# Spectral token attention, spectral mixer and recurrent feed-forward block with normalisations

A Trainium2 kernel in raw Bass, and a series of changes to it. Each change is traced through the code, then its result is given.

The kernel keeps tokens, Fourier modes and weights in large on-chip buffers and runs one hand-written program per engine. PE performs the Fourier transforms, transposes and mixing as matmuls into eight PSUM banks. ACT and DVE empty those banks, often on alternate turns through `empty`, while Pool does elementwise products and the residual add. Square roots go through a handshake in which DVE raises `root_of` and ACT answers with `root`. Named semaphores order the engines, both for data and for the right to touch a PSUM bank.

## The inputs

The reference program's inputs, by name, type and shape:

~~~text
x: float32 [4, 32, 128, 128]
L0_conv_key_w: float32 [1, 16, 16, 9, 2]
L0_conv_key_skip_w: float32 [1, 16]
L0_conv_key_skip_b: float32 [16]
L0_conv_query_w: float32 [1, 16, 16, 9, 2]
L0_conv_query_skip_w: float32 [1, 16]
L0_conv_query_skip_b: float32 [16]
L0_conv_value_w: float32 [1, 16, 16, 9, 2]
L0_conv_value_skip_w: float32 [1, 16]
L0_conv_value_skip_b: float32 [16]
L0_conv_proj_w: float32 [16, 1, 32, 17, 2]
L0_conv_proj_skip_w: float32 [16, 1]
L0_conv_proj_skip_b: float32 [1]
L0_conv_norm1_g: float32 [1]
L0_conv_norm1_b: float32 [1]
L0_conv_attn_norm_g: float32 [1]
L0_conv_attn_norm_b: float32 [1]
L0_conv_norm2_g: float32 [1]
L0_conv_norm2_b: float32 [1]
L0_conv_mixer_w1: float32 [1, 1, 32, 17, 2]
L0_conv_mixer_skip_w1: float32 [1, 1]
L0_conv_mixer_skip_b1: float32 [1]
L0_conv_mixer_norm_g1: float32 [1]
L0_conv_mixer_norm_b1: float32 [1]
L0_conv_mixer_w2: float32 [1, 1, 32, 17, 2]
L0_conv_mixer_skip_w2: float32 [1, 1]
L0_conv_mixer_skip_b2: float32 [1]
L0_conv_mixer_norm_g2: float32 [1]
L0_conv_mixer_norm_b2: float32 [1]
L0_conv_mixer_out_g: float32 [1]
L0_conv_mixer_out_b: float32 [1]
L0_ffn_W: float32 [128, 128]
L0_ffn_V: float32 [128, 128]
L0_ffn_gamma: float32 [128]
L0_ffn_beta: float32 [128]
~~~

## The kernel

This version passes the check below. Parts that the changes do not touch are left out, as marked.

~~~python
from contextlib import ExitStack
import numpy as np
import concourse.bass as bass
from concourse import mybir
F32 = mybir.dt.float32
I32 = mybir.dt.int32
ALU = mybir.AluOpType
ACT = mybir.ActivationFunctionType
AX = mybir.AxisListType
NT, H, W = 128, 128, 128
NB, TB = 4, 32
NH, HG = 16, 4
MH, MW = 32, 16
MODES = MW * 2 * MH
LH, LW = 16, 8
NF = 65
PIX = H * W
LN_C_EPS, EPS = 1e-6, 1e-5
XC = 8
XR = H // XC
LN_DVE = 6
G4 = NT // 4
STEPS, BURN = 32, 10
Q = H // STEPS
CHUNKS = TB * Q
TOL = 1e-6
FUNCS = [("c", 0), ("c", 32)] + [("c", k) for k in range(1, 32)] + [("s", k) for k in range(1, 33)]
COS = {k: i for i, (f, k) in enumerate(FUNCS) if f == "c"}
SIN = {k: i for i, (f, k) in enumerate(FUNCS) if f == "s"}
SCALARS = ["norm1_g", "attn_norm_g", "attn_norm_b", "norm2_g", "norm2_b", "mixer_norm_g1",
           "mixer_norm_b1", "mixer_norm_g2", "mixer_out_g", "mixer_out_b", "mixer_skip_w1",
           "mixer_skip_b1", "mixer_skip_w2"]
ROW_AT = {n: (i, 1) for i, n in enumerate(SCALARS)}
for _i, _n in enumerate(["query_skip_w", "key_skip_w", "value_skip_w", "proj_skip_w"]):
    ROW_AT[_n] = (len(SCALARS) + NH * _i, NH)
ROW_W = len(SCALARS) + 4 * NH
ROW_AT["mixer_w1"] = (ROW_W, MH * 17 * 2)
ROW_AT["mixer_w2"] = (ROW_W + MH * 17 * 2, MH * 17 * 2)
ROW_N = ROW_W + 2 * MH * 17 * 2
def constants():
    n = np.arange(128)
    def func(f, k):
        a = 2 * np.pi * n * k / 128
        return np.cos(a) if f == "c" else np.sin(a)
    basis = np.stack([func(f, k) for f, k in FUNCS], 1) / 128
    g = np.zeros((128, 64))
    for k in range(32):
        g[:, k] = func("c", k) * (1 if k == 0 else 2 ** 0.5)
    for k in range(1, 32):
        g[:, 31 + k] = func("s", k) * 2 ** 0.5
    g = g * 8 / 128
    gram = np.concatenate([g, g * 2 ** 0.5], 1)
    edge = np.stack([func("c", 32), func("s", 32)], 1) * 8 / 128 * 2 ** 0.5
    h = np.concatenate([np.arange(16), np.arange(-16, 0)])
    ah = 2 * np.pi * np.outer(n, h) / 128
    ch, sh = np.cos(ah), np.sin(ah)
    row_modes = np.concatenate([ch, -sh, -sh, -ch], 1) / 128
    aw = 2 * np.pi * np.outer(n, np.arange(17)) / 128
    cw, sw = np.cos(aw), np.sin(aw)
    col_modes = np.concatenate([cw, -sw, -sw, -cw, sw, cw], 1) / 128
    basis17 = np.concatenate([cw, sw[:, 1:]], 1) / 128
    fr = np.zeros((128, 128))
    fr[:64] = np.concatenate([ch.T, -sh.T], 0)
    block = np.zeros((128, 512))
    for j in range(4):
        block[32 * j:32 * j + 16, 128 * j:128 * j + 128] = 2 * cw.T[1:17]
        block[32 * j + 16:32 * j + 32, 128 * j:128 * j + 128] = 2 * sw.T[1:17]
    at, out, x = {}, [], 0
    for name, p in (("ident", np.eye(128)), ("basis", basis), ("gram", gram), ("edge", edge),
                    ("row_modes", row_modes), ("col_modes", col_modes), ("basis17", basis17),
                    ("fr", fr), ("block", block), ("ones", np.ones((128, 128)))):
        at[name] = (x, p.shape[1])
        out.append(p)
        x += p.shape[1]
    return np.concatenate(out, 1).astype(np.float32), at
CONST, CONST_AT = constants()
def metaformer(nc, t, out):
# ... lines 78 to 81 left out
    with ctx:
        def sb(name, shape, dt=F32):
            return ctx.enter_context(nc.sbuf_tensor(name, shape, dt))
        def sem(name):
            return ctx.enter_context(nc.semaphore(name))
        PS = ctx.enter_context(nc.psum_tensor("PS", [128, 8, 512], F32))
        CST = sb("CST", [128, CONST.shape[1]])
        def const(name):
            a, n = CONST_AT[name]
            return CST[:, a:a + n]
# ... lines 92 to 97 left out
        SML = sb("SML", [128, 2624])
        FLAG = sb("FLAG", [1, 1], I32)
        def flat(a):
            n = 1
            for k in a.shape:
                n *= k
            names = "abcde"[:len(a.shape)]
            v = a.rearrange(" ".join(names) + " -> (" + " ".join(names) + ")") if len(names) > 1 else a
            return v.unsqueeze(0)
# ... lines 107 to 124 left out
        xlow_t = BIG2[:, 14532:14788].rearrange("m (r t) -> m r t", r=2)
        cbd = BIG2[:, 14788:14916]
        cf = BIG2[:, 14916:15044]
        k1x = BIG2[:, 15044:15172]
        c32 = BIG2[:, 15172:15204]
        g_c = BIG2[:, 15204:15236]
        sel_x = BIG2[:, 15272:15784].rearrange("t (b p) -> t b p", b=NB)
        sel_w = BIG2[0:NH, 15784:16296].rearrange("n (g p) -> n g p", g=4)
        sq_dump = BIG2[:, 12288:13312]
        smax = BIG2[:, 15236:15252]
        ssum = BIG2[:, 15252:15268]
        row1 = BIG3[0:1, 0:ROW_N]
        row_var = BIG3[:, 2816:2944]
        vr = BIG3[:, 2944:3072]
        p1 = BIG3[:, 0:NF * NT].rearrange("h (f t) -> h f t", t=NT)
        wcp = BIG3[0:NH, 8320:8320 + 1088 + 3 * 288 + 2]
        w_proj = wcp[:, 0:1088].rearrange("n (h w r) -> n h w r", h=MH, r=2)
        w_val = wcp[:, 1088:1376].rearrange("n (h w r) -> n h w r", h=LH, r=2)
# ... lines 143 to 152 left out
        PRM = BIG3[:, 12544:12544 + ROW_N]
# ... lines 154 to 198 left out
        def s(name):
            if name not in scn:
                scn[name] = len(scn)
                assert len(scn) <= 64
            return sc[:, scn[name]:scn[name] + 1]
        def prm(name):
            a, n = ROW_AT[name]
            return PRM[:, a:a + n]
        def modes(a):
            return a.rearrange("t (w r h) -> t w r h", r=2, h=MH)
# ... lines 209 to 211 left out
        def S(name):
            if name not in sems:
                sems[name] = sem(name)
            return sems[name]
        def bank(k):
            return PS[:, k, :]
        cx_ps = PS[:, 0:2, :].rearrange("t a n -> t (a n)")
# ... lines 219 to 223 left out
        def emptied(e, name, n):
            if (n + 1) // 2:
                e.wait_ge(S(name + "_act"), (n + 1) // 2)
            if n // 2:
                e.wait_ge(S(name + "_dve"), n // 2)
        def empty(e, name, n0, n1, move):
            act = e is scalar_engine
            for n in range(n0, n1):
                if (n % 2 == 0) == act:
                    e.wait_ge(S(name + "_filled"), n + 1)
                    move(e, n).then_inc(S(name + ("_act" if act else "_dve")), 1)
        def copy(e, o, i):
            return e.activation(o, i, ACT.Copy) if e is scalar_engine else e.tensor_copy(o, i)
        def move_col(e, n):
            return copy(e, x_w[:, 4 * n:4 * n + 4, :].rearrange("w h t -> w (h t)"), bank(n % 4))
        def move_p1(e, n):
            k = P1_N[n]
            return copy(e, p1[:, :, 7 * n:7 * n + k],
                        PS[:, n % 4, 0:NF * k].rearrange("h (t f) -> h f t", f=NF))
        def move_rx(e, n):
            return copy(e, rx[:, 4 * n:4 * n + 4, :].rearrange("f j t -> f (j t)"), bank(n % 4))
        def move_zt(base):
            return lambda e, n: copy(e, zt[:, :, 4 * n:4 * n + 4],
                                     PS[0:64, base + n % 4, :].rearrange("k (p t) -> k t p", p=4))
        def move_ta(ta, base):
            return lambda e, n: copy(e, ta[:, 4 * n:4 * n + 4, :].rearrange("k g n -> k (g n)"),
                                     bank(base + n % 4))
        def move_p2(e, n):
            k = P2_N[n]
            return copy(e, p2[:, :, 15 * n:15 * n + k],
                        PS[:, 4 + n % 4, 0:33 * k].rearrange("w (t f) -> w f t", f=33))
        def move_lnw(e, n):
            return copy(e, ln_w[:, n % 2, :, :].rearrange("w t h -> w (t h)"), bank(n % 2))
# ... lines 257 to 277 left out
        def _(sp):
            sp.dma_start(CST[:, :], t["const"]).then_inc(S("const_in"), 16)
            for c in range(XC):
                r = slice(XR * c, XR * c + XR)
                sp.dma_start(x_t[:, r, :], x_tok[:, r, :]).then_inc(S(f"x_in{c}"), 16)
            sp.wait_ge(S("y_filled"), 1)
            for g in range(G4):
                if g >= 3:
                    sp.wait_ge(S("xa"), g - 2)
                sp.dma_start(stage[:, g % 3, :, :],
                             x_row[:, 4 * g:4 * g + 4, :]).then_inc(S(f"stage_in{g % 3}"), 16)
            for g in range(G4):
                sp.wait_ge(S("result"), g + 1)
                sp.dma_start(out_row[:, 4 * g:4 * g + 4, :],
                             a0[:, 4 * g:4 * g + 4, :]).then_inc(S("stored"), 16)
            sp.wait_ge(S("stored"), 16 * G4)
        SMALL_IN = 10
        @block.gpsimd
        def _(pool):
            seq = [0]
            def link(ins):
                seq[0] += 1
                ins.then_inc(S("pool_seq"), 1)
                pool.wait_ge(S("pool_seq"), seq[0])
            pool.wait_ge(S("w_in"), 16 * SMALL_IN)
            wv, ps = wcp[:, 1952:1953], wcp[:, 1953:1954]
            lows = [slice(0, 8), slice(24, 32)]
# ... lines 305 to 308 left out
            def b(r, lo=None, w=MW):
                v = w_proj[:, :, 1:1 + w, r] if lo is None else w_proj[:, lo, 1:1 + w, r]
                return v.rearrange("n h w -> n w h")
            def a(r, k):
                return w_val[:, 8 * k:8 * k + 8, 1:9, r].rearrange("n h w -> n w h")
            for r in range(2):
                link(pool.tensor_scalar(wy[:, :, r, :], b(r), wv, None, ALU.mult))
            for k, lo in enumerate(lows):
# ... lines 317 to 322 left out
                for r in range(2):
                    o = wy[:, 0:LW, r, lo]
                    link(pool.tensor_scalar(tk, a(r, k), ps, None, ALU.mult))
                    link(pool.tensor_tensor(o, o, tk, ALU.add))
            pool.wait_ge(S("const_in"), 16)
            pool.wait_ge(S("p1_filled"), len(P1_N))
            for k in range(4):
                pool.tensor_copy(sel_x[:, k, :].rearrange("t (n s) -> t n s", n=HG),
# ... lines 331 to 333 left out
            last.then_inc(S("wy"), 1)
            pool.wait_ge(S("m_low"), 1)
            mb = mqk[:, 1, :].unsqueeze(2).to_broadcast([128, NH, NT])
            xb = [xlow_t[:, k, :].unsqueeze(1).to_broadcast([128, NH, NT]) for k in range(2)]
            pool.tensor_tensor(u_p, mb, xb[1], ALU.mult).then_inc(S("u_prod"), 1)
            pool.tensor_tensor(u_q, mb, xb[0], ALU.mult).then_inc(S("u_prod"), 1)
            for n in range(16):
                hg, bb = n // 4, n % 4
                if n == 0:
                    pool.wait_ge(S("rep"), 16)
                    pool.wait_ge(S("u_prod"), 2)
                    pool.wait_ge(S("cbd"), 1)
                if n >= 2:
                    pool.wait_ge(S("prod_used"), n - 1)
                pool.tensor_tensor(prod[:, n % 2, 1, :, 1, :], xrep[:, bb, :, 0, :], wr[:, hg, :, 1, :],
                                   ALU.mult).then_inc(S("prod_pool"), 1)
            pool.wait_ge(S("kap"), 1)
            for g in range(32):
                pool.wait_ge(S("a0"), g + 1)
                if g == 0:
                    pool.wait_ge(S("mix_filled"), 32)
                w = slice(4 * g, 4 * g + 4)
                pool.tensor_tensor(m1[:, :, w], a0[:, :, w], kap.unsqueeze(2).to_broadcast([128, NT, 4]),
                                   ALU.mult).then_inc(S("ka0"), 1)
            pool.wait_ge(S("ka0"), 32)
            for g in range(G4):
                pool.wait_ge(S(f"stage_in{g % 3}"), 16 * (g // 3 + 1))
                v = a0[:, 4 * g:4 * g + 4, :]
                pool.tensor_tensor(v, v, stage[:, g % 3, :, :], ALU.add).then_inc(S("xa"), 1)
        @block.tensor
        def _(pe):
            def mm(o, l, r, start=True, stop=True, **k):
                return pe.matmul(o, l, r, start=start, stop=stop, **k)
            def tr(o, i):
                n = i.partition_size() if callable(i.partition_size) else i.partition_size
                return pe.matmul(o, i, ident[0:n, 0:n], is_transpose=True, start=True, stop=True)
            pe.wait_ge(S("const_in"), 16)
            pe.wait_ge(S("row_in"), 16 * len(ROW_AT))
            for k in range(5):
                a, b = 512 * k, min(512 * k + 512, ROW_N)
                mm(PS[:, (4, 5, 6, 7, 0)[k], 0:b - a], ones[0:1, :], row1[:, a:b]).then_inc(S("prm_filled"), 1)
            pe.wait_ge(S("w_in"), 16 * SMALL_IN)
            pe.wait_ge(S("prm"), 5)
            pe.wait_ge(S("qk_c"), 1)
            for k in range(4):
# ... lines 379 to 381 left out
            def gram(n):
                emptied(pe, "col", n + 1)
                for h in range(4 * n, 4 * n + 4):
                    last = mm(PS[:, 7, 0:128], x_w[:, h, :], x_w[:, h, :], h == 0, h == H - 1)
                return last
# ... lines 387 to 407 left out
            for w in range(1, 17):
                o = PS[:, 4 + (w - 1) // 8, 64 * ((w - 1) % 8):64 * ((w - 1) % 8) + 64]
                mm(o, p1[:, COS[w], :], row_modes[:, 0:64], True, False)
                last = mm(o, p1[:, SIN[w], :], row_modes[:, 64:128], False, True)
            last.then_inc(S("modes_filled"), 1)
            for j in range(8):
                if j >= 4:
# ... lines 415 to 439 left out
            for n in range(16):
# ... lines 441 to 447 left out
                else:
# ... lines 449 to 451 left out
                    if n == 8:
                        pe.wait_ge(S("ts"), 1)
                mm(bank(n % 4), sel, r).then_inc(S("rep_filled"), 1)
                if n == 3:
                    pe.wait_ge(S("g_s"), 1)
# ... lines 457 to 467 left out
            last.then_inc(S("pt_filled"), 1)
            pe.wait_ge(S("cbd"), 1)
            tr(PS[:, 6, 0:128], cbd).then_inc(S("c_filled"), 1)
            pe.wait_ge(S("cft"), 1)
            tr(PS[:, 6, 128:256], cft)
# ... lines 473 to 478 left out
            for n in range(16):
# ... lines 480 to 488 left out
                last.then_inc(S("prod_used"), 1)
            mm(PS[0:1, 6, 0:1], ones[0:1, 0:1], ones[0:1, 0:1]).then_inc(S("y_filled"), 1)
            pe.wait_ge(S("dg"), 1)
            mm(PS[:, 6, 384:512], ones, dg).then_inc(S("bc_filled"), 1)
            pe.wait_ge(S("acft"), 1)
            for g in range(32):
                if g >= 4:
                    pe.wait_ge(S("a0"), g - 3)
                for w in range(4 * g, 4 * g + 4):
                    last = mm(PS[:, 4 + g % 4, 128 * (w % 4):128 * (w % 4) + 128], x_t[:, :, w], acft)
                last.then_inc(S("mix_filled"), 1)
                if g == 3:
                    pe.wait_ge(S("kap_dg"), 1)
                    mm(PS[:, 3, 0:128], ones, dg).then_inc(S("kap_filled"), 1)
            def inverse(i, z3, ta, zb, tb, b_free, consumed):
                for n in range(8):
                    if n >= 4:
                        emptied(pe, f"zt{i}", n - 3)
                    for p in range(4 * n, 4 * n + 4):
                        part, w = p // 16, p % 16
                        last = tr(PS[0:64, zb + n % 4, 128 * (p % 4):128 * (p % 4) + 128],
                                  z3[:, w, 1 - part:3 - part, :])
                    last.then_inc(S(f"zt{i}_filled"), 1)
                emptied(pe, f"zt{i}", 8)
                for n in range(8):
                    if n >= 4:
                        emptied(pe, f"ta{i}", n - 3)
                    for g in range(4 * n, 4 * n + 4):
                        last = mm(PS[:, tb + n % 4, 128 * (g % 4):128 * (g % 4) + 128],
                                  zt[:, 4 * g:4 * g + 4, :], fr[0:64, :])
                    last.then_inc(S(f"ta{i}_filled"), 1)
            pe.wait_ge(S("z3_1"), 1)
            pe.wait_ge(S("kap"), 1)
            pe.wait_ge(S("a0"), 32)
            inverse(1, z3_1, ta1, 0, 4, None, None)
            emptied(pe, "ta1", 8)
            for g in range(G4):
                if g >= 4:
                    pe.wait_ge(S("u_sum"), g - 3)
                mm(bank(g % 4), ta1[:, g, :], block_w).then_inc(S("b1_filled"), 1)
            for g, k in enumerate(P2_N):
                if g >= 4:
# ... lines 531 to 542 left out
                    a = 34 if h > 0 else 68
                    last = mm(o, p2[:, 16 + abs(h), :], col_modes[:, a:a + 34], False, True)
            last.then_inc(S("x1_filled"), 1)
            pe.wait_ge(S("rowsq"), 1)
            mm(PS[:, 3, 0:1], dg, ones[:, 0:1]).then_inc(S("sq_filled"), 1)
            pe.wait_ge(S("dg2"), 1)
            mm(PS[:, 3, 128:256], ones, dg)
            pe.wait_ge(S("z0"), 1)
            tr(PS[0:64, 3, 256:384], z0).then_inc(S("z0t_filled"), 1)
            pe.wait_ge(S("z0t"), 1)
            mm(PS[:, 3, 384:512], fr[0:64, :], z0t).then_inc(S("g0_filled"), 1)
            pe.wait_ge(S("z3_2"), 1)
            pe.wait_ge(S("g0"), 1)
            inverse(2, z3_2, ta2, 4, 0, None, None)
            emptied(pe, "ta2", 8)
            def hidden(k):
                pe.wait_ge(S("ln2_act"), k + 1)
                pe.wait_ge(S("ln2_dve"), k + 1)
                for n in range(4 * k, 4 * k + 5):
# ... lines 562 to 565 left out
                            last = tr(PS[:, n % 2, 128 * j:128 * j + 128], m1[:, 4 * n + j, :])
                        last.then_inc(S("lnw_filled"), 1)
                    if n > 4 * k:
                        emptied(pe, "lnw", n)
                        if n >= 3:
                            pe.wait_ge(S("wx"), n - 2)
                        mm(bank(2 + (n - 1) % 2), w_t, ln_w[:, (n - 1) % 2, :, :].rearrange("w t h -> w (t h)")
                           ).then_inc(S("wx_filled"), 1)
            for g in range(G4):
                if g >= 4:
                    pe.wait_ge(S("x1"), g - 3)
                mm(bank(4 + g % 4), ta2[:, g, :], block_w).then_inc(S("b2_filled"), 1)
                if g >= 8 and g % 4 == 3:
                    hidden(g // 4 - 2)
            hidden(6)
            hidden(7)
            def sweep(p0, k0, j0):
                for dj in range(2):
                    j = j0 + dj
                    for q in range(Q):
                        pe.wait_ge(S("state"), 4 * (p0 + dj) + q - 3)
                        mm(PS[:, q + 4 * dj, 0:128], v_t, y_s[:, q, (j - 1) % STEPS, :]).then_inc(S("vy"), 1)
                with pe.Fori(1, (STEPS - j0) // 2) as i:
                    for dj in range(2):
                        for q in range(Q):
                            pe.wait_ge(S("state"), i * (2 * Q) + (4 * (p0 + dj) + q - 3))
                            mm(PS[:, q + 4 * dj, 0:128], v_t,
                               BIG3[:, bass.ds(i * (2 * NT) + NT * (j0 + dj - 1 + STEPS * q), NT)]).then_inc(S("vy"), 1)
            def judge(p):
                pe.wait_ge(S("gap"), 1)
                tr(PS[0:1, 0, 0:128], s("gap")).then_inc(S("gap_filled"), 1)
# ... lines 597 to 602 left out
                              y_s[:, :, :, 4 * g + j].rearrange("d q j -> d (q j)"))
                last.then_inc(S("yt_filled"), 1)
        @block.scalar
        def _(act):
            for name, (a, n) in ROW_AT.items():
                act.dma_start(row1[:, a:a + n], flat(t[name])).then_inc(S("row_in"), 16)
            act.dma_start(wcp[:, 0:1088], t["proj_w"].rearrange("n o h w r -> n (o h w r)")).then_inc(S("w_in"), 16)
            for name, a in (("value_w", 1088), ("key_w", 1376), ("query_w", 1664)):
                act.dma_start(wcp[:, a:a + 288], t[name].rearrange("o n h w r -> n (o h w r)")).then_inc(S("w_in"), 16)
            act.dma_start(wcp[:, 1952:1953], t["value_skip_w"].rearrange("o n -> n o")).then_inc(S("w_in"), 16)
            act.dma_start(wcp[:, 1953:1954], t["proj_skip_w"]).then_inc(S("w_in"), 16)
            act.dma_start(w_t, t["W"]).then_inc(S("w_in"), 16)
            act.dma_start(v_t, t["V"]).then_inc(S("w_in"), 16)
            act.dma_start(s("gamma"), t["gamma"].unsqueeze(1)).then_inc(S("w_in"), 16)
            act.dma_start(s("beta"), t["beta"].unsqueeze(1)).then_inc(S("w_in"), 16)
            roots = [0]
            def root(o, i):
                roots[0] += 1
                act.wait_ge(S("root_of"), roots[0])
                act.activation(o, i, ACT.Sqrt).then_inc(S("root"), 1)
            for k in range(5):
                a, b = 512 * k, min(512 * k + 512, ROW_N)
                act.wait_ge(S("prm_filled"), k + 1)
                act.activation(PRM[:, a:b], PS[:, (4, 5, 6, 7, 0)[k], 0:b - a], ACT.Copy).then_inc(S("prm"), 1)
            act.wait_ge(S("wt_filled"), 1)
            act.activation(aqk.rearrange("m k n -> m (k n)"), PS[:, 4, 0:64], ACT.Copy)
            act.activation(w_t, PS[:, 5, 0:128], ACT.Copy)
            act.activation(v_t, PS[:, 5, 128:256], ACT.Copy).then_inc(S("wt"), 1)
            for c in range(XC):
                root(ln_r[:, XR * c:XR * c + XR], ln_tmp[:, c % 2, :])
                if c:
                    empty(act, "col", 4 * c - 4, 4 * c, move_col)
                act.wait_ge(S("ln_coef"), c + 1)
                for r in range(XR * c + LN_DVE, XR * c + XR):
                    last = act.activation(x_t[:, r, :], x_t[:, r, :], ACT.Identity,
                                          scale=ln_r[:, r:r + 1], bias=ln_b[:, r:r + 1])
                last.then_inc(S("ln_act"), 1)
            empty(act, "col", 4 * XC - 4, 4 * XC, move_col)
            root(s("s1"), s("rt"))
            act.wait_ge(S("s1"), 1)
            empty(act, "p1", 0, len(P1_N), move_p1)
            act.wait_ge(S("t0"), 1)
            act.activation(ts, modes_ps, ACT.Copy, scale=s("s1")).then_inc(S("ts"), 1)
            empty(act, "rx", 0, 8, move_rx)
            for n in range(16):
                act.wait_ge(S("rep_filled"), n + 1)
                act.activation(rep[:, 512 * n:512 * n + 512], bank(n % 4), ACT.Copy).then_inc(S("rep"), 1)
            act.wait_ge(S("s_shift"), 1)
            act.activation(prob, scr, ACT.Exp).then_inc(S("s_exp"), 1)
            act.wait_ge(S("pt_filled"), 1)
            act.activation(prob_t.rearrange("p g t -> p (g t)"), bank(4), ACT.Copy).then_inc(S("prob_t"), 1)
            act.wait_ge(S("cx_filled"), 1)
            act.activation(sq_dump, cx_ps, ACT.Square, accum_out=s("p_cx")).then_inc(S("p_cx"), 1)
            act.wait_ge(S("ma"), 1)
            act.activation(ztmp, ma, ACT.Square, accum_out=s("p_ma")).then_inc(S("p_ma"), 1)
            root(s("al"), s("rt"))
            root(s("rm"), s("rt"))
            for g in range(32):
                if g == 6:
                    act.wait_ge(S("zw"), 1)
                    act.activation(ztmp, zw, ACT.Square, accum_out=s("p_z1")).then_inc(S("p_z1"), 1)
                if g == 14:
                    root(s("r1"), s("rt"))
                act.wait_ge(S("mix_filled"), g + 1)
                act.activation(a0[:, :, 4 * g:4 * g + 4],
                               PS[:, 4 + g % 4, :].rearrange("h (w t) -> h t w", w=4), ACT.Copy).then_inc(S("a0"), 1)
            empty(act, "zt1", 0, 8, move_zt(0))
            empty(act, "ta1", 0, 8, move_ta(ta1, 4))
            for g in range(G4):
                act.wait_ge(S("u_sum"), g + 1)
                v = m1[:, 4 * g:4 * g + 4, :]
                act.activation(v, v, ACT.Gelu, bias=s("cu")).then_inc(S("m1"), 1)
            empty(act, "p2", 0, len(P2_N), move_p2)
            act.wait_ge(S("z2"), 1)
            act.activation(z2q.rearrange("t (k w) -> t k w", w=MW),
                           z2.rearrange("t h r w -> t (h r) w")[:, :, 1:17], ACT.Square,
                           accum_out=s("p_z2")).then_inc(S("p_z2"), 1)
            root(s("r2"), s("rt"))
            root(s("ro"), s("rt"))
            empty(act, "zt2", 0, 8, move_zt(4))
            act.wait_ge(S("xa"), G4)
            empty(act, "ta2", 0, 8, move_ta(ta2, 0))
            for k in range(XC + 2):
# ... lines 686 to 700 left out
                if k >= 2:
                    c = k - 2
                    for n in range(4 * c, 4 * c + 5):
                        if n < 4 * c + 4:
                            if n >= 2 and n % 2 == 0:
                                act.wait_ge(S("wx_filled"), n - 1)
                            empty(act, "lnw", n, n + 1, move_lnw)
                        if n > 4 * c:
                            act.wait_ge(S("wx_filled"), n)
                            act.activation(wx[:, 4 * n - 4:4 * n, :].rearrange("d t h -> d (t h)"),
                                           bank(2 + (n - 1) % 2), ACT.Copy).then_inc(S("wx"), 1)
            root(s("bs"), s("rt"))
            act.wait_ge(S("bn_ab"), 1)
            act.wait_ge(S("bn"), G4)
            for q in range(2):
                act.activation(z_s[:, q, :, :], wx[:, :, STEPS * q:STEPS * q + STEPS].rearrange("d t j -> d j t"),
                               ACT.Identity, scale=s("bs"), bias=s("bb")).then_inc(S("z_act"), 1)
            def sweep(p0, k0, j0):
                if j0:
# ... lines 720 to 733 left out
        def _(dve):
            seq = [0]
            def link(ins):
                seq[0] += 1
                ins.then_inc(S("dve_seq"), 1)
                dve.wait_ge(S("dve_seq"), seq[0])
            TT, TS, STT = dve.tensor_tensor, dve.tensor_scalar, dve.scalar_tensor_tensor
            roots = [0]
            def inv_root(o, i, eps, times=None):
                roots[0] += 1
                TS(s("rt"), i, eps, None, ALU.add).then_inc(S("root_of"), 1)
                dve.wait_ge(S("root"), roots[0])
                link(dve.reciprocal(o, o))
                if times is not None:
                    link(TT(o, o, times, ALU.mult))
# ... lines 749 to 762 left out
            def ln_coefs(c, done):
                roots[0] += 1
                dve.wait_ge(S("root"), roots[0])
                r, b = ln_r[:, XR * c:XR * c + XR], ln_b[:, XR * c:XR * c + XR]
                link(dve.reciprocal(r, r))
                STT(b, ln_tmp[:, 2 + c % 2, :], -0.5, r, ALU.mult, ALU.mult).then_inc(S(done), 1)
                dve.wait_ge(S(done), c + 1)
# ... lines 770 to 785 left out
            link(TS(s("v0"), s("v0"), 1.0 / H, None, ALU.mult))
            dve.wait_ge(S("prm"), 5)
            inv_root(s("s1"), s("v0"), EPS, prm("norm1_g"))
            dve.tensor_copy(s("x0"), s("s1")).then_inc(S("s1"), 1)
# ... lines 790 to 803 left out
            empty(dve, "p1", 0, len(P1_N), move_p1)
            dve.wait_ge(S("modes_filled"), 1)
            dve.tensor_copy(t0, modes_ps).then_inc(S("t0"), 1)
            dve.wait_ge(S("ts"), 1)
            tsm = modes(ts)
# ... lines 809 to 818 left out
            TT(edge_p[:, 2:33], e[:, 2:33, 0], e[:, 33:64, 1], ALU.add)
            link(TT(edge_p[:, 33:64], e[:, 33:64, 0], e[:, 2:33, 1], ALU.subtract))
            TS(edge_p[:, 1:2], edge_p[:, 1:2], half, None, ALU.mult).then_inc(S("edge_p"), 1)
            dve.wait_ge(S("edge_t_filled"), 1)
            dve.tensor_copy(edge_t, PS[0:64, 6, 256:384]).then_inc(S("edge_t"), 1)
            dve.wait_ge(S("xlow_filled"), 1)
            dve.tensor_copy(xlow_t.rearrange("m r t -> m (r t)"), PS[:, 4, 0:256]).then_inc(S("m_low"), 1)
            dve.wait_ge(S("m_low"), 1)
            mb = mqk[:, 0, :].unsqueeze(2).to_broadcast([128, NH, NT])
            xb = [xlow_t[:, k, :].unsqueeze(1).to_broadcast([128, NH, NT]) for k in range(2)]
            TT(u_re, mb, xb[0], ALU.mult)
            link(TT(u_im, mb, xb[1], ALU.mult))
            dve.wait_ge(S("g_filled"), 1)
            TS(g_s, PS[:, 7, 0:NT], s("s1"), None, ALU.mult).then_inc(S("g_s"), 1)
            dve.wait_ge(S("u_prod"), 1)
            TT(u_re, u_re, u_p, ALU.subtract)
            dve.wait_ge(S("u_prod"), 2)
            TT(u_im, u_im, u_q, ALU.add).then_inc(S("u"), 1)
            dve.wait_ge(S("g_t_filled"), 1)
# ... lines 838 to 847 left out
            link(dve.tensor_reduce(smax, scr, AX.X, ALU.max))
            TT(scr, scr, smax.unsqueeze(2).to_broadcast([128, NH, TB]), ALU.subtract).then_inc(S("s_shift"), 1)
            dve.wait_ge(S("s_exp"), 1)
            link(dve.tensor_reduce(ssum, prob, AX.X, ALU.add))
            link(dve.reciprocal(ssum, ssum))
            TT(prob, prob, ssum.unsqueeze(2).to_broadcast([128, NH, TB]), ALU.mult).then_inc(S("prob"), 1)
            dve.wait_ge(S("prob"), 1)
            link(TT(stmp, prob, pswv.unsqueeze(2).to_broadcast([128, NH, TB]), ALU.mult))
            link(dve.tensor_reduce(c32, stmp.rearrange("t n s -> t s n"), AX.X, ALU.add))
            for b in range(NB):
                tb = slice(TB * b, TB * b + TB)
                last = dve.tensor_copy(cbd[tb, tb], c32[tb, :])
            last.then_inc(S("cbd"), 1)
            dve.wait_ge(S("c_filled"), 1)
            STT(cft, PS[:, 6, 0:NT], s("s1"), ident, ALU.mult, ALU.add).then_inc(S("cft"), 1)
# ... lines 863 to 867 left out
            for n in range(16):
                hg, b = n // 4, n % 4
                if n >= 2:
                    dve.wait_ge(S("prod_used"), n - 1)
                TT(prod[:, n % 2, 0], xrep[:, b], wr[:, hg, :, 0:1, :].to_broadcast([128, MW, 2, MH]), ALU.mult)
                STT(prod[:, n % 2, 1, :, 0, :], xrep[:, b, :, 1, :], -1.0, wr[:, hg, :, 1, :],
                    ALU.mult, ALU.mult).then_inc(S("prod_dve"), 1)
            dve.wait_ge(S("y_filled"), 1)
            link(dve.tensor_copy(y_m, y_ps))
            dve.wait_ge(S("p_cx"), 1)
            TT(ma, cx_ps, y_m, ALU.add).then_inc(S("ma"), 1)
            dve.wait_ge(S("ma"), 1)
            dve.wait_ge(S("p_ma"), 1)
            TS(s("q"), s("q"), 1.0 / PIX, None, ALU.mult)
            link(TT(s("x0"), s("p_ma"), s("p_cx"), ALU.subtract))
            link(STT(s("va"), s("x0"), 2.0, s("q"), ALU.mult, ALU.add))
            inv_root(s("al"), s("va"), EPS, prm("attn_norm_g"))
            TS(dg, ident, s("al"), None, ALU.mult).then_inc(S("dg"), 1)
            link(TT(s("x0"), s("al"), s("al"), ALU.mult))
            link(TT(s("x0"), s("x0"), s("va"), ALU.mult))
            dve.wait_ge(S("bc_filled"), 1)
            TT(acft, cft, PS[:, 6, 384:512], ALU.mult).then_inc(S("acft"), 1)
            inv_root(s("rm"), s("x0"), EPS, prm("norm2_g"))
            link(TT(s("kappa"), s("rm"), prm("mixer_skip_w1"), ALU.mult))
            TS(dg, ident, s("kappa"), None, ALU.mult).then_inc(S("kap_dg"), 1)
            TT(s("sm"), s("rm"), s("al"), ALU.mult)
            w1 = prm("mixer_w1").rearrange("t (h w r) -> t r w h", r=2, w=17)[:, :, 1:17, :]
            mam, zwm, ztm, ym = modes(ma), modes(zw), modes(ztmp), modes(y_m)
            TT(zwm[:, :, 0, :], mam[:, :, 0, :], w1[:, 0], ALU.mult)
            TT(zwm[:, :, 1, :], mam[:, :, 0, :], w1[:, 1], ALU.mult)
            TT(ztm[:, :, 0, :], mam[:, :, 1, :], w1[:, 1], ALU.mult)
            link(TT(ztm[:, :, 1, :], mam[:, :, 1, :], w1[:, 0], ALU.mult))
            TT(zwm[:, :, 0, :], zwm[:, :, 0, :], ztm[:, :, 0, :], ALU.subtract)
            TT(zwm[:, :, 1, :], zwm[:, :, 1, :], ztm[:, :, 1, :], ALU.add).then_inc(S("zw"), 1)
            dve.wait_ge(S("zw"), 1)
            link(TS(y_m, y_m, s("al"), None, ALU.mult))
            dve.wait_ge(S("kap_filled"), 1)
            dve.tensor_copy(kap, PS[:, 3, 0:NT]).then_inc(S("kap"), 1)
            link(TT(s("x0"), s("sm"), s("sm"), ALU.mult))
            dve.wait_ge(S("p_z1"), 1)
            link(STT(s("x0"), s("p_z1"), 2.0, s("x0"), ALU.mult, ALU.mult))
            inv_root(s("r1"), s("x0"), EPS, prm("mixer_norm_g1"))
# ... lines 910 to 921 left out
            for g in range(G4 + 3):
                if g < G4:
                    dve.wait_ge(S("b1_filled"), g + 1)
                    v = m1[:, 4 * g:4 * g + 4, :].rearrange("h t w -> h (t w)")
                    TT(v, bank(g % 4), v, ALU.add).then_inc(S("u_sum"), 1)
                if g >= 3:
                    dve.wait_ge(S("m1"), g - 2)
# ... lines 929 to 932 left out
            TT(bet, st2[:, :, 4], st2[:, :, 4], ALU.mult)
            link(TT(dg, st2[:, :, 2], st2[:, :, 5], ALU.add))
            link(TT(kap, kap, bet, ALU.add))
            STT(dg, kap, float(W // 2), dg, ALU.mult, ALU.add).then_inc(S("rowsq"), 1)
            empty(dve, "p2", 0, len(P2_N), move_p2)
            dve.wait_ge(S("x1_filled"), 1)
            for k, n in enumerate(X1_N):
                last = dve.tensor_copy(x1m[:, 15 * k:15 * k + n].rearrange("t h r w -> t (h r w)"), PS[:, k, 0:34 * n])
            link(last)
            w2 = prm("mixer_w2").rearrange("t (h w r) -> t r h w", r=2, w=17)
            TT(z2[:, :, 0, :], x1m[:, :, 0, :], w2[:, 0], ALU.mult)
            TT(z2[:, :, 1, :], x1m[:, :, 0, :], w2[:, 1], ALU.mult)
            TT(z2t[:, :, 0, :], x1m[:, :, 1, :], w2[:, 1], ALU.mult)
            link(TT(z2t[:, :, 1, :], x1m[:, :, 1, :], w2[:, 0], ALU.mult))
            TT(z2[:, :, 0, :], z2[:, :, 0, :], z2t[:, :, 0, :], ALU.subtract)
            TT(z2[:, :, 1, :], z2[:, :, 1, :], z2t[:, :, 1, :], ALU.add).then_inc(S("z2"), 1)
            dve.wait_ge(S("z2"), 1)
            gg = z2g
            TT(gg[:, 0:15], z2[:, 1:16, 0, 0], z2[:, 31:16:-1, 0, 0], ALU.add)
# ... lines 952 to 979 left out
            link(TT(s("bt"), s("ro"), k2, ALU.mult))
            TS(dg, ident, s("bt"), None, ALU.mult).then_inc(S("dg2"), 1)
            link(TT(s("x1"), s("bt"), mean1, ALU.mult))
            link(TT(s("cb"), prm("mixer_out_b"), prm("attn_norm_b"), ALU.add))
# ... lines 984 to 986 left out
            for r in range(2):
                last = STT(z3_2[:, :, 1 + r, :], z2[:, :, r, 1:17].rearrange("t h w -> t w h"), s("alpha"),
                           ym[:, :, r, :], ALU.mult, ALU.add)
            link(last)
            TS(z3_2[:, :, 0, :], z3_2[:, :, 2, :], -1.0, None, ALU.mult).then_inc(S("z3_2"), 1)
            dve.wait_ge(S("z0t_filled"), 1)
            dve.tensor_copy(bet, PS[:, 3, 128:256])
            dve.tensor_copy(z0t, PS[0:64, 3, 256:384]).then_inc(S("z0t"), 1)
            dve.wait_ge(S("g0_filled"), 1)
            dve.tensor_copy(g0, PS[:, 3, 384:512]).then_inc(S("g0"), 1)
            empty(dve, "zt2", 0, 8, move_zt(4))
            dve.wait_ge(S("xa"), G4)
            empty(dve, "ta2", 0, 8, move_ta(ta2, 0))
            for k in range(XC + 2):
                if k < XC:
                    for g in range(4 * k, 4 * k + 4):
# ... lines 1003 to 1005 left out
                        dve.wait_ge(S("b2_filled"), g + 1)
                        TT(v, v, bank(4 + g % 4), ALU.add).then_inc(S("x1"), 1)
                    dve.wait_ge(S("x1"), 4 * k + 4)
                    ln_stats(k, a0, EPS, None)
# ... lines 1010 to 1015 left out
                if k >= 2:
                    c = k - 2
                    for n in range(4 * c, 4 * c + 5):
                        if n < 4 * c + 4:
                            if n >= 2 and n % 2 == 1:
                                dve.wait_ge(S("wx_filled"), n - 1)
                            empty(dve, "lnw", n, n + 1, move_lnw)
                        if n > 4 * c:
                            dve.wait_ge(S("wx"), n)
                            dve.bn_stats(bn_st[:, n - 1, :],
                                         wx[:, 4 * n - 4:4 * n, :].rearrange("d t h -> d (t h)")).then_inc(S("bn"), 1)
            dve.wait_ge(S("bn"), G4)
            link(dve.bn_aggr(sc[:, 60:62], bn_st.rearrange("d g c -> d (g c)")))
            inv_root(s("bs"), sc[:, 61:62], EPS, s("gamma"))
            link(TT(s("x0"), sc[:, 60:61], s("bs"), ALU.mult))
            TT(s("bb"), s("beta"), s("x0"), ALU.subtract).then_inc(S("bn_ab"), 1)
            dve.wait_ge(S("bn_ab"), 1)
            dve.wait_ge(S("wx"), G4)
            for q in range(2, 4):
                TS(z_s[:, q, :, :], wx[:, :, STEPS * q:STEPS * q + STEPS].rearrange("d t j -> d j t"),
                   s("bs"), s("bb"), ALU.mult, ALU.add).then_inc(S("z_dve"), 1)
            def shifted(o, last):
                dve.tensor_copy(o[:, 1:Q, :], last[:, 0:Q - 1, :])
                link(dve.tensor_copy(o[:, 0, 1:NT], last[:, Q - 1, 0:NT - 1]))
                link(dve.memset(o[:, 0, 0:NT:TB], 0.0))
# ... lines 1041 to 1057 left out
            def starts(p):
                dve.wait_ge(S("state"), Q * p)
                shifted(start_a, y_s[:, :, STEPS - 1, :])
                dve.tensor_copy(y_s[:, :, STEPS - 1, :], start_a).then_inc(S("state"), Q)
            def judge(p):
                dve.wait_ge(S("state"), Q * p)
                shifted(start_b, y_s[:, :, STEPS - 1, :])
                link(TT(start_b, start_b, start_a, ALU.subtract))
                link(TT(start_b, start_b, start_b, ALU.mult))
                dve.tensor_reduce(s("gap"), start_b, AX.XY, ALU.max).then_inc(S("gap"), 1)
                dve.wait_ge(S("gap_filled"), 1)
                link(dve.tensor_reduce(sc[0:1, 63:64], PS[0:1, 0, 0:NT], AX.X, ALU.max))
                link(TS(sc[0:1, 63:64], sc[0:1, 63:64], TOL * TOL, None, ALU.is_le))
                TS(FLAG[0:1, 0:1], sc[0:1, 63:64], -1.0, 1.0, ALU.mult, ALU.add).then_inc(S("judged"), 1)
            recur(dve, sweep, starts, judge)
            for g in range(G4):
                dve.wait_ge(S("yt_filled"), g + 1)
                v = a0[:, 4 * g:4 * g + 4, :].rearrange("h t w -> h (t w)")
                TT(v, v, bank(g % 8), ALU.add).then_inc(S("result"), 1)
_NAMES = ["x", "L0_conv_key_w", "L0_conv_key_skip_w", "L0_conv_query_w", "L0_conv_query_skip_w",
          "L0_conv_value_w", "L0_conv_value_skip_w", "L0_conv_proj_w", "L0_conv_proj_skip_w",
# ... lines 1079 to 1083 left out
def kernel(**inputs):
# ... lines 1085 to 1088 left out
    for name in _NAMES + ["const"]:
        a = np.ascontiguousarray(CONST if name == "const" else inputs[name])
        arrays[f"in_{name}"] = a
        tensors[name.replace("L0_conv_", "").replace("L0_ffn_", "")] = nc.dram_tensor(
            f"in_{name}", a.shape, mybir.dt.from_np(a.dtype), kind="ExternalInput").ap()
    out = nc.dram_tensor("out_x", inputs["x"].shape, F32, kind="ExternalOutput").ap()
# ... lines 1095 to 1098 left out
~~~

## The check

Each version is built for the chip and then run in the instruction-level simulator with its race detector on. The run must end, and the outputs must be finite and agree with the reference within bounds. A version can fail by a data race (a PSUM bank conflict among them), a semaphore race, a deadlock, NaN or inf, wrong values, a read of memory that it has not written, or a refusal by the build. The simulator fills memory that was never written with NaN and refuses most reads of bytes that still belong to an earlier tile.

## Change 1, to the kernel above

~~~diff
--- before.py
+++ after.py
@@ -130,7 +130,6 @@
         g_c = BIG2[:, 15204:15236]
         sel_x = BIG2[:, 15272:15784].rearrange("t (b p) -> t b p", b=NB)
         sel_w = BIG2[0:NH, 15784:16296].rearrange("n (g p) -> n g p", g=4)
-        sq_dump = BIG2[:, 12288:13312]
         smax = BIG2[:, 15236:15252]
         ssum = BIG2[:, 15252:15268]
         row1 = BIG3[0:1, 0:ROW_N]
@@ -341,8 +340,6 @@
                 hg, bb = n // 4, n % 4
                 if n == 0:
                     pool.wait_ge(S("rep"), 16)
-                    pool.wait_ge(S("u_prod"), 2)
-                    pool.wait_ge(S("cbd"), 1)
                 if n >= 2:
                     pool.wait_ge(S("prod_used"), n - 1)
                 pool.tensor_tensor(prod[:, n % 2, 1, :, 1, :], xrep[:, bb, :, 0, :], wr[:, hg, :, 1, :],
@@ -497,9 +494,6 @@
                 for w in range(4 * g, 4 * g + 4):
                     last = mm(PS[:, 4 + g % 4, 128 * (w % 4):128 * (w % 4) + 128], x_t[:, :, w], acft)
                 last.then_inc(S("mix_filled"), 1)
-                if g == 3:
-                    pe.wait_ge(S("kap_dg"), 1)
-                    mm(PS[:, 3, 0:128], ones, dg).then_inc(S("kap_filled"), 1)
             def inverse(i, z3, ta, zb, tb, b_free, consumed):
                 for n in range(8):
                     if n >= 4:
@@ -517,6 +511,9 @@
                         last = mm(PS[:, tb + n % 4, 128 * (g % 4):128 * (g % 4) + 128],
                                   zt[:, 4 * g:4 * g + 4, :], fr[0:64, :])
                     last.then_inc(S(f"ta{i}_filled"), 1)
+            pe.wait_ge(S("kap_dg"), 1)
+            pe.wait_ge(S("a0"), 29)
+            mm(PS[:, 3, 0:128], ones, dg).then_inc(S("kap_filled"), 1)
             pe.wait_ge(S("z3_1"), 1)
             pe.wait_ge(S("kap"), 1)
             pe.wait_ge(S("a0"), 32)
@@ -546,7 +543,7 @@
             pe.wait_ge(S("rowsq"), 1)
             mm(PS[:, 3, 0:1], dg, ones[:, 0:1]).then_inc(S("sq_filled"), 1)
             pe.wait_ge(S("dg2"), 1)
-            mm(PS[:, 3, 128:256], ones, dg)
+            mm(PS[:, 3, 128:256], ones, dg).then_inc(S("bet_filled"), 1)
             pe.wait_ge(S("z0"), 1)
             tr(PS[0:64, 3, 256:384], z0).then_inc(S("z0t_filled"), 1)
             pe.wait_ge(S("z0t"), 1)
@@ -569,6 +566,7 @@
                         emptied(pe, "lnw", n)
                         if n >= 3:
                             pe.wait_ge(S("wx"), n - 2)
+                            pe.wait_ge(S("bn"), n - 2)
                         mm(bank(2 + (n - 1) % 2), w_t, ln_w[:, (n - 1) % 2, :, :].rearrange("w t h -> w (t h)")
                            ).then_inc(S("wx_filled"), 1)
             for g in range(G4):
@@ -641,7 +639,7 @@
             root(s("s1"), s("rt"))
             act.wait_ge(S("s1"), 1)
             empty(act, "p1", 0, len(P1_N), move_p1)
-            act.wait_ge(S("t0"), 1)
+            act.wait_ge(S("modes_filled"), 1)
             act.activation(ts, modes_ps, ACT.Copy, scale=s("s1")).then_inc(S("ts"), 1)
             empty(act, "rx", 0, 8, move_rx)
             for n in range(16):
@@ -652,8 +650,10 @@
             act.wait_ge(S("pt_filled"), 1)
             act.activation(prob_t.rearrange("p g t -> p (g t)"), bank(4), ACT.Copy).then_inc(S("prob_t"), 1)
             act.wait_ge(S("cx_filled"), 1)
-            act.activation(sq_dump, cx_ps, ACT.Square, accum_out=s("p_cx")).then_inc(S("p_cx"), 1)
+            act.wait_ge(S("y_filled"), 1)
+            act.activation(ztmp, cx_ps, ACT.Square, accum_out=s("p_cx")).then_inc(S("p_cx"), 1)
             act.wait_ge(S("ma"), 1)
+            act.wait_ge(S("p_cx"), 1)
             act.activation(ztmp, ma, ACT.Square, accum_out=s("p_ma")).then_inc(S("p_ma"), 1)
             root(s("al"), s("rt"))
             root(s("rm"), s("rt"))
@@ -990,8 +990,9 @@
             link(last)
             TS(z3_2[:, :, 0, :], z3_2[:, :, 2, :], -1.0, None, ALU.mult).then_inc(S("z3_2"), 1)
             dve.wait_ge(S("z0t_filled"), 1)
+            dve.tensor_copy(z0t, PS[0:64, 3, 256:384]).then_inc(S("z0t"), 1)
+            dve.wait_ge(S("bet_filled"), 1)
             dve.tensor_copy(bet, PS[:, 3, 128:256])
-            dve.tensor_copy(z0t, PS[0:64, 3, 256:384]).then_inc(S("z0t"), 1)
             dve.wait_ge(S("g0_filled"), 1)
             dve.tensor_copy(g0, PS[:, 3, 384:512]).then_inc(S("g0"), 1)
             empty(dve, "zt2", 0, 8, move_zt(4))
@@ -1021,9 +1022,8 @@
                                 dve.wait_ge(S("wx_filled"), n - 1)
                             empty(dve, "lnw", n, n + 1, move_lnw)
                         if n > 4 * c:
-                            dve.wait_ge(S("wx"), n)
-                            dve.bn_stats(bn_st[:, n - 1, :],
-                                         wx[:, 4 * n - 4:4 * n, :].rearrange("d t h -> d (t h)")).then_inc(S("bn"), 1)
+                            dve.wait_ge(S("wx_filled"), n)
+                            dve.bn_stats(bn_st[:, n - 1, :], bank(2 + (n - 1) % 2)).then_inc(S("bn"), 1)
             dve.wait_ge(S("bn"), G4)
             link(dve.bn_aggr(sc[:, 60:62], bn_st.rearrange("d g c -> d (g c)")))
             inv_root(s("bs"), sc[:, 61:62], EPS, s("gamma"))
~~~

The change removes two waits before Pool's first `prod` write, moves the `kap_filled` matmul behind a wait for `a0` at 29, squares into `ztmp`, and lets `bn_stats` read PSUM. Two things are to be checked: whether Pool's first `prod` write still follows every use that `u_prod` and `cbd` ordered, and whether `a0` can reach 29 given what ACT's `root(s("r1"), s("rt"))` waits for.

Pool's first `prod` write still waits for `rep` at 16. ACT raises `rep` in sixteen copies that stand behind its `ts` activation on a strict FIFO queue. That write is therefore reached only after `ts`, which is traced last.

PE now waits for `a0` at 29 before the `kap_filled` matmul. ACT's loop stops at `if g == 14:` in `root(s("r1"), s("rt"))`, with `a0` at 14. DVE raises that `root_of` only after `dve.wait_ge(S("kap_filled"), 1)`. PE waits for ACT, ACT for DVE and DVE for PE: a deadlock. It too lies behind `ts` in ACT's program.

The `modes_filled` matmuls write banks 4 and 5. DVE waits for `modes_filled` and reads them in `dve.tensor_copy(t0, modes_ps)`. ACT now waits for the same `modes_filled` and reads them into `ts`; no line puts it behind `t0`. The Trainium skill's page "PSUM — Partial Sum Buffer" counts two engines' reads of one bank and quadrant as a collision, so the two unordered reads race.

Verdict: it fails with a data race.

Result: the version failed with a data race.

~~~text
PsumBankConflict: PSUM bank conflict (core 0): Activation READ(PS) and the earlier DVE READ(PS) both use PSUM bank 4, partitions 0-31, and nothing orders them: the earlier instruction is DVE instruction #295 and engine Activation is only synchronized with DVE instructions through #294. Two engines may not access one 2048-byte PSUM bank within the same 32-partition quadrant at the same time, reads included and whether or not their bytes overlap (here partitions 0-127 on DVE and 0-127 on Activation): the bank is one single-ported RAM per partition and the hardware does not arbitrate. On trn2 the NEFF runs to completion and NRT reports TRAINIUM_NC_ERROR_TYPE_PSUM_COLLISION (NRT_EXEC_COMPLETED_WITH_ERR, code 1004), a colliding read can return corrupted data and a colliding Activation or DVE write is mostly dropped; measured for every pairing of a PE write, an Activation read or write and a DVE read or write in one block, clean across quadrants and across banks. Order the two with a semaphore wait, or put them on different banks. (neuron-cc's scheduler fences such pairs, in a pass concourse does not run; Tile serializes the accesses to each PSUM bank.)
[cut]
~~~

## Change 2, to the kernel above

~~~diff
--- before.py
+++ after.py
@@ -657,12 +657,10 @@
             act.activation(ztmp, ma, ACT.Square, accum_out=s("p_ma")).then_inc(S("p_ma"), 1)
             root(s("al"), s("rt"))
             root(s("rm"), s("rt"))
+            act.wait_ge(S("zw"), 1)
+            act.activation(ztmp, zw, ACT.Square, accum_out=s("p_z1")).then_inc(S("p_z1"), 1)
+            root(s("r1"), s("rt"))
             for g in range(32):
-                if g == 6:
-                    act.wait_ge(S("zw"), 1)
-                    act.activation(ztmp, zw, ACT.Square, accum_out=s("p_z1")).then_inc(S("p_z1"), 1)
-                if g == 14:
-                    root(s("r1"), s("rt"))
                 act.wait_ge(S("mix_filled"), g + 1)
                 act.activation(a0[:, :, 4 * g:4 * g + 4],
                                PS[:, 4 + g % 4, :].rearrange("h (w t) -> h t w", w=4), ACT.Copy).then_inc(S("a0"), 1)
~~~

The change moves ACT's square of `zw` and its `root(s("r1"), s("rt"))` from inside the `a0` loop to just before it. Two things are to be checked: whether DVE can reach its `inv_root` of `r1`, past its wait on `kap_filled`, before any `a0` increment, and whether ACT's calls of `root` keep the order in which DVE raises `root_of`.

ACT's square waits for `zw`, which DVE raises before its wait on `kap_filled`. PE's `kap_filled` matmul stands at `if g == 3:`, while PE's wait on `a0` is under `if g >= 4:`, so groups 0 to 3 fill banks 4 to 7 with `a0` at 0. The other wait there, `kap_dg`, needs DVE's `inv_root` of `rm`, and ACT's `root(s("rm"), s("rt"))` stands before the moved lines. DVE passes `kap_filled`, takes `p_z1` from the square and reaches `inv_root` of `r1` without any `a0` increment.

ACT calls `root` eight times in the `XC` loop, then for `s1`, `al`, `rm` and `r1`, so `r1` is call 12. No other call lay between the old and the new position. DVE's `inv_root` calls also run `s1`, `al`, `rm`, `r1`, so each request meets its own answer.

ACT then enters the loop. Its first copy lifts `a0` to 1, which frees PE's group 4, and the exchange runs on to 32.

Verdict: it passes the check.

Result: the version passed the check.

## Change 3, to the kernel above

~~~diff
--- before.py
+++ after.py
@@ -546,7 +546,7 @@
             pe.wait_ge(S("rowsq"), 1)
             mm(PS[:, 3, 0:1], dg, ones[:, 0:1]).then_inc(S("sq_filled"), 1)
             pe.wait_ge(S("dg2"), 1)
-            mm(PS[:, 3, 128:256], ones, dg)
+            mm(PS[:, 3, 128:256], ones, dg).then_inc(S("bet_filled"), 1)
             pe.wait_ge(S("z0"), 1)
             tr(PS[0:64, 3, 256:384], z0).then_inc(S("z0t_filled"), 1)
             pe.wait_ge(S("z0t"), 1)
@@ -569,6 +569,7 @@
                         emptied(pe, "lnw", n)
                         if n >= 3:
                             pe.wait_ge(S("wx"), n - 2)
+                            pe.wait_ge(S("bn"), n - 2)
                         mm(bank(2 + (n - 1) % 2), w_t, ln_w[:, (n - 1) % 2, :, :].rearrange("w t h -> w (t h)")
                            ).then_inc(S("wx_filled"), 1)
             for g in range(G4):
@@ -990,8 +991,9 @@
             link(last)
             TS(z3_2[:, :, 0, :], z3_2[:, :, 2, :], -1.0, None, ALU.mult).then_inc(S("z3_2"), 1)
             dve.wait_ge(S("z0t_filled"), 1)
+            dve.tensor_copy(z0t, PS[0:64, 3, 256:384]).then_inc(S("z0t"), 1)
+            dve.wait_ge(S("bet_filled"), 1)
             dve.tensor_copy(bet, PS[:, 3, 128:256])
-            dve.tensor_copy(z0t, PS[0:64, 3, 256:384]).then_inc(S("z0t"), 1)
             dve.wait_ge(S("g0_filled"), 1)
             dve.tensor_copy(g0, PS[:, 3, 384:512]).then_inc(S("g0"), 1)
             empty(dve, "zt2", 0, 8, move_zt(4))
@@ -1021,9 +1023,8 @@
                                 dve.wait_ge(S("wx_filled"), n - 1)
                             empty(dve, "lnw", n, n + 1, move_lnw)
                         if n > 4 * c:
-                            dve.wait_ge(S("wx"), n)
-                            dve.bn_stats(bn_st[:, n - 1, :],
-                                         wx[:, 4 * n - 4:4 * n, :].rearrange("d t h -> d (t h)")).then_inc(S("bn"), 1)
+                            dve.wait_ge(S("wx_filled"), n)
+                            dve.bn_stats(bn_st[:, n - 1, :], bank(2 + (n - 1) % 2)).then_inc(S("bn"), 1)
             dve.wait_ge(S("bn"), G4)
             link(dve.bn_aggr(sc[:, 60:62], bn_st.rearrange("d g c -> d (g c)")))
             inv_root(s("bs"), sc[:, 61:62], EPS, s("gamma"))
~~~

The change makes `bn_stats` read the PSUM bank instead of `wx`, with a `bn` wait on PE, and copies `z0t` before `bet`, with a new `bet_filled` semaphore. Two things are to be checked: whether banks 2 and 3 are rewritten only after both the `wx` copy and `bn_stats` have read them, and whether DVE's `bet` copy and PE's matmul into `PS[:, 3, 384:512]` are free of conflict.

PE's hidden matmul for `n` writes `bank(2 + (n - 1) % 2)`, last filled for `n - 2`. From `n` at 3 it waits for both `wx` and `bn` at `n - 2`, which ACT's copy and DVE's `bn_stats` of that fill raise. The rewrite follows both reads. The two reads, however, each wait only for `wx_filled` at `n`, so they can share a bank unordered: a second fault. PE calls `hidden` only after its wait on `g0`, so the place below comes first.

PE fills `PS[:, 3, 128:256]`, then `PS[0:64, 3, 256:384]`, waits for `z0t` at 1 and writes `PS[:, 3, 384:512]`. DVE raises `z0t` on its first copy; the copy into `bet` follows it. `bet_filled` puts the fill before that copy, and nothing puts the copy before PE's next write.

Once `z0t` is 1, DVE reads and PE writes bank 3 on partitions 0 to 127. The Trainium skill's page "PSUM — Partial Sum Buffer" says that disjoint columns of one bank and quadrant still collide, so this is a race.

Verdict: it fails with a data race.

Result: the version failed with a data race.

~~~text
PsumBankConflict: PSUM bank conflict (core 0): PE WRITE(PS) and the earlier DVE READ(PS) both use PSUM bank 3, partitions 0-31, and nothing orders them: the earlier instruction is DVE instruction #632 and engine PE is only synchronized with DVE instructions through #631. Two engines may not access one 2048-byte PSUM bank within the same 32-partition quadrant at the same time, reads included and whether or not their bytes overlap (here partitions 0-127 on DVE and 0-127 on PE): the bank is one single-ported RAM per partition and the hardware does not arbitrate. On trn2 the NEFF runs to completion and NRT reports TRAINIUM_NC_ERROR_TYPE_PSUM_COLLISION (NRT_EXEC_COMPLETED_WITH_ERR, code 1004), a colliding read can return corrupted data and a colliding Activation or DVE write is mostly dropped; measured for every pairing of a PE write, an Activation read or write and a DVE read or write in one block, clean across quadrants and across banks. Order the two with a semaphore wait, or put them on different banks. (neuron-cc's scheduler fences such pairs, in a pass concourse does not run; Tile serializes the accesses to each PSUM bank.)
[cut]
~~~

## Change 4, on top of change 2

~~~diff
--- before.py
+++ after.py
@@ -32,11 +32,10 @@
            "mixer_skip_b1", "mixer_skip_w2"]
 ROW_AT = {n: (i, 1) for i, n in enumerate(SCALARS)}
 for _i, _n in enumerate(["query_skip_w", "key_skip_w", "value_skip_w", "proj_skip_w"]):
-    ROW_AT[_n] = (len(SCALARS) + NH * _i, NH)
-ROW_W = len(SCALARS) + 4 * NH
-ROW_AT["mixer_w1"] = (ROW_W, MH * 17 * 2)
-ROW_AT["mixer_w2"] = (ROW_W + MH * 17 * 2, MH * 17 * 2)
-ROW_N = ROW_W + 2 * MH * 17 * 2
+    ROW_AT[_n] = (16 * (_i + 1), NH)
+ROW_AT["mixer_w1"] = (80, MH * 17 * 2)
+ROW_AT["mixer_w2"] = (80 + 1088, MH * 17 * 2)
+ROW_N = 80 + 2 * 1088
 def constants():
     n = np.arange(128)
     def func(f, k):
@@ -130,7 +129,6 @@
         g_c = BIG2[:, 15204:15236]
         sel_x = BIG2[:, 15272:15784].rearrange("t (b p) -> t b p", b=NB)
         sel_w = BIG2[0:NH, 15784:16296].rearrange("n (g p) -> n g p", g=4)
-        sq_dump = BIG2[:, 12288:13312]
         smax = BIG2[:, 15236:15252]
         ssum = BIG2[:, 15252:15268]
         row1 = BIG3[0:1, 0:ROW_N]
@@ -517,6 +515,9 @@
                         last = mm(PS[:, tb + n % 4, 128 * (g % 4):128 * (g % 4) + 128],
                                   zt[:, 4 * g:4 * g + 4, :], fr[0:64, :])
                     last.then_inc(S(f"ta{i}_filled"), 1)
+            pe.wait_ge(S("kap_dg"), 1)
+            pe.wait_ge(S("a0"), 29)
+            mm(PS[:, 3, 0:128], ones, dg).then_inc(S("kap_filled"), 1)
             pe.wait_ge(S("z3_1"), 1)
             pe.wait_ge(S("kap"), 1)
             pe.wait_ge(S("a0"), 32)
@@ -546,7 +547,7 @@
             pe.wait_ge(S("rowsq"), 1)
             mm(PS[:, 3, 0:1], dg, ones[:, 0:1]).then_inc(S("sq_filled"), 1)
             pe.wait_ge(S("dg2"), 1)
-            mm(PS[:, 3, 128:256], ones, dg)
+            mm(PS[:, 3, 128:256], ones, dg).then_inc(S("bet_filled"), 1)
             pe.wait_ge(S("z0"), 1)
             tr(PS[0:64, 3, 256:384], z0).then_inc(S("z0t_filled"), 1)
             pe.wait_ge(S("z0t"), 1)
@@ -569,6 +570,7 @@
                         emptied(pe, "lnw", n)
                         if n >= 3:
                             pe.wait_ge(S("wx"), n - 2)
+                            pe.wait_ge(S("bn"), n - 2)
                         mm(bank(2 + (n - 1) % 2), w_t, ln_w[:, (n - 1) % 2, :, :].rearrange("w t h -> w (t h)")
                            ).then_inc(S("wx_filled"), 1)
             for g in range(G4):
@@ -641,7 +643,7 @@
             root(s("s1"), s("rt"))
             act.wait_ge(S("s1"), 1)
             empty(act, "p1", 0, len(P1_N), move_p1)
-            act.wait_ge(S("t0"), 1)
+            act.wait_ge(S("modes_filled"), 1)
             act.activation(ts, modes_ps, ACT.Copy, scale=s("s1")).then_inc(S("ts"), 1)
             empty(act, "rx", 0, 8, move_rx)
             for n in range(16):
@@ -652,8 +654,10 @@
             act.wait_ge(S("pt_filled"), 1)
             act.activation(prob_t.rearrange("p g t -> p (g t)"), bank(4), ACT.Copy).then_inc(S("prob_t"), 1)
             act.wait_ge(S("cx_filled"), 1)
-            act.activation(sq_dump, cx_ps, ACT.Square, accum_out=s("p_cx")).then_inc(S("p_cx"), 1)
+            act.wait_ge(S("y_filled"), 1)
+            act.activation(ztmp, cx_ps, ACT.Square, accum_out=s("p_cx")).then_inc(S("p_cx"), 1)
             act.wait_ge(S("ma"), 1)
+            act.wait_ge(S("p_cx"), 1)
             act.activation(ztmp, ma, ACT.Square, accum_out=s("p_ma")).then_inc(S("p_ma"), 1)
             root(s("al"), s("rt"))
             root(s("rm"), s("rt"))
@@ -872,7 +876,6 @@
                     ALU.mult, ALU.mult).then_inc(S("prod_dve"), 1)
             dve.wait_ge(S("y_filled"), 1)
             link(dve.tensor_copy(y_m, y_ps))
-            dve.wait_ge(S("p_cx"), 1)
             TT(ma, cx_ps, y_m, ALU.add).then_inc(S("ma"), 1)
             dve.wait_ge(S("ma"), 1)
             dve.wait_ge(S("p_ma"), 1)
@@ -988,8 +991,9 @@
             link(last)
             TS(z3_2[:, :, 0, :], z3_2[:, :, 2, :], -1.0, None, ALU.mult).then_inc(S("z3_2"), 1)
             dve.wait_ge(S("z0t_filled"), 1)
+            dve.tensor_copy(z0t, PS[0:64, 3, 256:384]).then_inc(S("z0t"), 1)
+            dve.wait_ge(S("bet_filled"), 1)
             dve.tensor_copy(bet, PS[:, 3, 128:256])
-            dve.tensor_copy(z0t, PS[0:64, 3, 256:384]).then_inc(S("z0t"), 1)
             dve.wait_ge(S("g0_filled"), 1)
             dve.tensor_copy(g0, PS[:, 3, 384:512]).then_inc(S("g0"), 1)
             empty(dve, "zt2", 0, 8, move_zt(4))
@@ -1019,9 +1023,8 @@
                                 dve.wait_ge(S("wx_filled"), n - 1)
                             empty(dve, "lnw", n, n + 1, move_lnw)
                         if n > 4 * c:
-                            dve.wait_ge(S("wx"), n)
-                            dve.bn_stats(bn_st[:, n - 1, :],
-                                         wx[:, 4 * n - 4:4 * n, :].rearrange("d t h -> d (t h)")).then_inc(S("bn"), 1)
+                            dve.wait_ge(S("wx_filled"), n)
+                            dve.bn_stats(bn_st[:, n - 1, :], bank(2 + (n - 1) % 2)).then_inc(S("bn"), 1)
             dve.wait_ge(S("bn"), G4)
             link(dve.bn_aggr(sc[:, 60:62], bn_st.rearrange("d g c -> d (g c)")))
             inv_root(s("bs"), sc[:, 61:62], EPS, s("gamma"))
~~~

The change places the skip and mixer weight rows at multiples of 16, adds a second `kap_filled` matmul, squares into `ztmp`, drops or replaces waits, and makes `bn_stats` read PSUM. Two things are to be checked: whether every column of `row1` that the `prm_filled` matmuls read has been written, and whether the second matmul into `PS[:, 3, 0:128]` follows DVE's copy of it into `kap`.

`SCALARS` holds 13 names, which fill columns 0 to 12 of `row1`. The four skip weights now start at 16, 32, 48 and 64, each 16 wide, and `mixer_w1` starts at 80. ACT's loop over `ROW_AT` issues 19 DMAs, and none covers columns 13, 14 and 15. PE waits for `row_in` at 304, and its matmul for `k` at 0 reads `row1[:, 0:512]`, those three columns included. The view `p1` of the same bytes is written only after the `prm` copies. The simulator refuses this read. A chip would carry the stray values to `PRM` columns 13 to 15, which no `ROW_AT` entry names, so this read alone would do no harm there.

The second `kap_filled` matmul waits for `a0` at 29. ACT's root of `r1` precedes every `a0` copy and needs a `root_of` that DVE raises after its copy into `kap`, so that order holds.

ACT's new wait on `modes_filled` also lets ACT and DVE read `modes_ps` together, but PE raises `modes_filled` well after the first matmul.

Verdict: it reads memory that it has not written, or goes out of bounds.

Result: the version read memory that it had not written, or went out of bounds.

~~~text
RuntimeError: Attempt to read data for sbuf tensor BIG3 (id: 9) accessed memory that's partially uninitialized
~~~

## Change 5, to the kernel above

~~~diff
--- before.py
+++ after.py
@@ -517,6 +517,9 @@
                         last = mm(PS[:, tb + n % 4, 128 * (g % 4):128 * (g % 4) + 128],
                                   zt[:, 4 * g:4 * g + 4, :], fr[0:64, :])
                     last.then_inc(S(f"ta{i}_filled"), 1)
+            pe.wait_ge(S("kap_dg"), 1)
+            pe.wait_ge(S("a0"), 29)
+            mm(PS[:, 3, 0:128], ones, dg).then_inc(S("kap_filled"), 1)
             pe.wait_ge(S("z3_1"), 1)
             pe.wait_ge(S("kap"), 1)
             pe.wait_ge(S("a0"), 32)
@@ -546,7 +549,7 @@
             pe.wait_ge(S("rowsq"), 1)
             mm(PS[:, 3, 0:1], dg, ones[:, 0:1]).then_inc(S("sq_filled"), 1)
             pe.wait_ge(S("dg2"), 1)
-            mm(PS[:, 3, 128:256], ones, dg)
+            mm(PS[:, 3, 128:256], ones, dg).then_inc(S("bet_filled"), 1)
             pe.wait_ge(S("z0"), 1)
             tr(PS[0:64, 3, 256:384], z0).then_inc(S("z0t_filled"), 1)
             pe.wait_ge(S("z0t"), 1)
~~~

The change adds a second matmul of `ones` and `dg` into `PS[:, 3, 0:128]`, behind waits on `kap_dg` and on `a0` at 29, and a `bet_filled` increment on a later matmul. Two things are to be checked: whether the second write follows DVE's copy of those bytes into `kap`, and whether `a0` can reach 29 without the second `kap_filled` increment.

The first `kap_filled` matmul remains at `if g == 3:`. DVE waits for `kap_filled` at 1, copies `PS[:, 3, 0:NT]` into `kap`, and later in its program raises `root_of` in its `inv_root` of `r1`. ACT needs that `root_of` at `if g == 14:`. The increment that lifts `a0` to 29 belongs to `g` at 28, so it stands behind DVE's copy, and PE's wait puts the second write after that read. The next printed write of `dg` follows DVE's waits on `b1_filled`, which PE raises after the added matmul, so its operand is intact.

PE has issued all 32 mix groups before it reaches the added lines; the last of them waits for `a0` at 28. DVE's printed wait on `kap_filled` asks for 1, which the first matmul supplies. ACT's root of `r1` is therefore answered, and its loop makes 32 copies from 32 `mix_filled` increments, past the 29 that PE wants.

The second increment lifts `kap_filled` to 2, above the wait for 1. No printed line waits for `bet_filled`, so that increment blocks nothing.

Verdict: it passes the check.

Result: the version passed the check.
